# A change to a kernel

A Trainium2 kernel in raw Bass. Each change is traced through the code before it is run; then its result is given, and at the end why.

## The inputs

The reference program's inputs, by name, type and shape:

~~~text
L0_attn_x: float32 [8, 512, 128]
L0_attn_Wq: float32 [128, 128]
L0_attn_Wk: float32 [128, 128]
L0_attn_Wv: float32 [128, 128]
L0_attn_Wo: float32 [128, 128]
L0_attn_wA: float32 [128, 32]
L0_attn_wB: float32 [32, 128]
L0_attn_conv_w: float32 [128, 3]
L0_attn_beta_w: float32 [128, 16]
L0_attn_g_w: float32 [128, 16]
L0_attn_g_b: float32 [16]
L0_attn_qnorm_w: float32 [8]
L0_attn_knorm_w: float32 [8]
L0_ffn_keys: float32 [16, 128]
L0_ffn_w1: float32 [16, 512, 128]
L0_ffn_b1: float32 [16, 512]
L0_ffn_w2: float32 [16, 128, 512]
L0_ffn_b2: float32 [16, 128]
L0_ffn_rw: float32 [16, 128]
L0_ffn_rb: float32 [16]
L0_c: float32 [8, 128]
L0_wmod: float32 [128, 768]
L1_attn_W_in: float32 [128, 288]
L1_attn_w_conv: float32 [4, 1, 288]
L1_attn_b_conv: float32 [288]
L1_attn_theta: float32 [1, 1, 32, 4, 4]
L1_attn_decay_slopes: float32 [28]
L1_attn_anchor_slopes: float32 [4]
L1_attn_score_scale: float32 [32]
L1_attn_deriv_logits: float32 [3]
L1_attn_norm_scale: float32 [32]
L1_attn_W_re: float32 [16, 4]
L1_attn_W_im: float32 [16, 4]
L1_attn_W_out: float32 [128, 128]
L1_ffn_W_fc: float32 [512, 128]
L1_ffn_W_proj: float32 [128, 512]
L1_c: float32 [8, 128]
L1_wmod: float32 [128, 768]
~~~

## The kernel

This version passes the check below. Parts that the changes do not touch are left out, as marked.

~~~python
import itertools
import math
import numpy as np
import concourse.bass as bass
from concourse import mybir
from contextlib import ExitStack
F32, BF16 = mybir.dt.float32, mybir.dt.bfloat16
ACT, ALU, AX = mybir.ActivationFunctionType, mybir.AluOpType, mybir.AxisListType
B, T, D = 8, 512, 128
NT = T // 128
H, DH = 16, 8
G4 = 4
C = 16
NC = T // C
E, TOPK, F = 16, 4, 512
NF = F // 128
KH, HD, M = 32, 4, 4
# ... lines 18 to 20 left out
def const_columns():
    at = 0
    for name, width in (("ident", 128), ("block8", 128), ("gather", 8 * 128), ("spread", 8 * 128),
# ... lines 24 to 26 left out
                        ("rep4", 128), ("block4", 128)):
# ... lines 28 to 31 left out
def constants():
# ... lines 33 to 41 left out
    put("gather", g)
# ... lines 43 to 59 left out
    put("block4", p // 4 == q // 4)
    return c
class Event:
    def __init__(self, sem, times=1, rounds=None):
        self.sem, self.times, self.rounds = sem, times, rounds
# ... lines 65 to 78 left out
def semaphore_ranges(sems):
    runs = []
    for n in sorted(s.num for s in sems):
        if runs and runs[-1][-1] + 1 == n:
            runs[-1].append(n)
        else:
            runs.append([n])
# ... lines 86 to 89 left out
def places(nc, ctx, dram, names):
    w = {}
    for k in names:
        shape = list(dram["s_" + k].shape)
        w[k] = ctx.enter_context(nc.sbuf_tensor("s_" + k, shape, F32))[tuple(slice(None) for _ in shape)]
    return w
def load_small(nc, dram, w, label):
    loaded = nc.alloc_semaphore(label + "_small")
    with nc.Block() as block:
        @block.sync
        def _(sp):
# ... lines 101 to 134 left out
}
ORDER_END = {
    'pe': ('bwwwwbbbbbbbbbbbbwbbbbbbbbwbbbbbbbbbbbbbwwwbbwwwwbbbbbbwwbwwbwwbwbbrwwwbwwbwwbrwwbrbwwwwwwbwwbwwbwwb'
           'brwwwbbwwbrwbbrbbbbbwwbwwbwwbwwbbwbwwbwwbwwwwbbwbwwbwwwwwwbwbbwwwwwwwwwwwwwwbwwwwwbbwwbbwwwwwwwwwwww'
           'wwwwwwwwwwwbbwwwwwbbbbbbbbbwwbbwbbwbwbbbbbbbbbwwwwwbbbbbbbwwbbbbwwwbbbbbbbbbbwwwwbbbbbbwbbbbbbbbwbbb'
           'bbbbwwbbbbbbbwwbbbbbbbwwwwbbbbbbbbbwbbbbbwwwbbbbbbbwwbbbbbbbbbbbbwwwbbbbbwwwwwwwwwwbwwwwb'),
    've': ('bbbbbbbbbbbbbrbrbbrbbbbbbrbrbrrrrrrrrrbrbrbrrbrrrrbrbrbrbrrrbbbbbbbbbbbbbbbbbbbbbbbbbbbbbbbbbbbbbbbb'
           'bbbbbbbbbbbbbbbbbbbbbbbbbb'),
    'act': ('bbbbbbbbbbbbbbbbbbbbbbrrrrrrrbrbbbbbbbbbbbbbbbbbb'),
    'po': ('bbbbrbbbrrrrrrrrrrbrrrrbrbrbbbbbb'),
}
ROUTE_THEN_PLAN = 'r' * 25 + 'p' * 20
ORDER_C = {
    'pe': ('wwwwwwwwwwwwwwwwwwwwwwwwwwwwwwwwwwwwwwwwwwwwffffmfmfffmmmmmmmmmmmfmmmmfmffbmmmmmbmbbmbbmmmbfbbbmmmmm'
           'mmfbmffbmmmmbbmmbbmmmbfbbbmmmmmmmfbmffbmmmmbbmmbbmmmbfbbbmmmmmmmfbmffbmmmmbbmmbbmmmbfbbbmmmmmmmfbmff'
           'bmmmmbbmmbbmmmbfbbbmmmmmmmfbmffbmmmmbbmmbbmmmbbbbmmmmmmmbmmmmmbmbbmbbmmmbbbbmmmmmmbbbbbbbbbb'),
    've': ('ggggffdfkkkggggfkfkfffffgmmmmfmmmmmmmmmmggmggffffggfffmfmmmmgbmmmmmgbmmmmmmfbbbffbfmfffggmmmmfmmggmm'
           'mmbmmmmbmmssbbbsbmmssfgffgfsmmfffmmmmsfsssggmmmmbmssbsmmmmbbbmbmmssffgffgsmfffmmmmmsfsssggmmmbmmssbs'
           'mmmmbbbmbmmsfsfgffgsmfffmmmmmsfsssgmmmmmmbmmmbmsssmmbbbsbssmfmffmfmmfffmssssfmmmmmmbmmmbmsssmmbbbsbs'
           'smfmffmfmmfmssssmmmmmmbmmbmmbbbsbssmmsssmmmmssssssssbsssbsbbbsbsssssssssss'),
    'act': ('ffffffffffffffffffmffmmfmmmmfffffffffffffffmffmfmmbbmmmmffmfffffbfbfmffbffbbbbfbbbfffbmmmmfbbbmmmmmm'
           'bbfffffffffbfffbbbbffbbbfffbmmmmfbbbmmmmmbbmfffffffffbfffbbbbffbbbfffbmmmmfbbbmmmmmbbmfffffffffbfffb'
           'bbbffbbbfffbmmmmfbbbmmmmmmbbfffffffffbfffbbbbffbbbfffbmmmmfbbbmmmmmmbbfffffffffbfffbbbbffbbbfbmmmmbb'
# ... lines 158 to 165 stand in the diff
    while True:
        nc.tensor.matmul(out, square, square, start=True, stop=True, skip_group_check=True)
        yield
def wait_for(engine, event):
    engine.wait_ge(*event)
    return
    yield
def weave(order, **streams):
    for name in order:
        next(streams[name], None)
    for name, left in streams.items():
        if name != 'w':
            for _ in left:
                pass
def layer0_attention(nc, ps, xs, cst, wts, mods, dram, hrows, R):
    ctx = ExitStack()
    with ctx:
        def sb(name, shape, dt=F32):
            return ctx.enter_context(nc.sbuf_tensor("a_" + name, shape, dt))
        made = []
        def ev(name, n=1, rounds=None):
            made.append(ctx.enter_context(nc.semaphore("a_" + name)))
            return Event(made[-1], n, rounds)
        phase = Phase()
        def of_front(name, n=1):
            return ev(name, n, phase.fronts)
        def of_back(name, n=1):
            return ev(name, n, phase.backs)
        def con(name):
            lo, hi = CONST[name]
            return cst[:, lo:hi]
# ... lines 197 to 205 left out
        cut = [prep[:, T * i:T * i + T] for i in range(11)]
# ... lines 207 to 269 left out
        MJOBS = [(i, g, i) for i in range(NT) for g in range(G4)] + [(i, g, j) for i, j in PAIRS for g in range(G4)]
# ... lines 271 to 275 left out
        over = ev("over", 4)
        e_stats, e_mv, e_lnv, e_rstd, e_xn = of_front("stats", NT), of_front("mv", NT), of_front("lnv"), of_front("rstd"), of_front("xn", NT)
        e_xT, e_hT, e_proj, e_uA = of_front("xT"), of_front("hT"), of_front("proj", 7), of_front("uA")
        e_sq, e_sum, e_log, e_inv = of_front("sq", 3), of_front("sum", 3), of_front("log", 3), of_front("inv", 3)
# ... lines 280 to 303 left out
        e_tail, e_y, e_out, e_end = of_back("tail", 2 * NT + 1), of_back("y"), of_back("out"), of_back("end")
        V = RouteEvents(ev, phase.routes, phase.backs)
        rolled = (e_pk, e_pq, e_pm)
        e_edge, e_blank = ev("edge"), ev("blank", 2)
# ... lines 308 to 313 left out
        def of_last(event, k=None):
            sem, count = event(k)
            return sem, count - event.times
# ... lines 317 to 319 left out
        def _(sp):
            sp.wait_ge(*setup_pool(3))
            def front():
# ... lines 323 to 334 left out
            front()
            sp.wait_ge(*R.listed())
            for n in range(1, B + 1):
                next_phase(sp, *([e_out] if n >= 2 else []), *([V.into] if n >= 3 else [V.begun] if n == 2 else []))
                sp.dma_start(gate_row[:, :], dram["s_gate0"][:, n - 1, :]).then_inc(e_gate.sem, 16)
                if n < B:
                    front()
# ... lines 342 to 355 left out
        def _(po):
# ... lines 357 to 363 left out
            def front(over_back):
# ... lines 365 to 416 left out
            weave('', f=front(False))
            po.wait_ge(*setup_pool())
            next_phase(po, e_uU, e_uX, e_tS)
            weave(ORDER['po'], b=back(), f=front(True))
            for n in range(2, B):
                next_phase(po, e_uU, e_uX, e_tS, e_x, e_mulv)
                weave(ORDER_ROUTE['po'], b=back(), f=front(True), r=route_pool(nc, po, R, V, hrows))
            next_phase(po, e_uU, e_uX, e_tS, e_x, e_mulv)
            def blanks():
                po.wait_ge(*of_last(e_m))
                rows = blank.rearrange("p (f d) -> p f d", d=ROW)
                nc.gpsimd.memset(rows[:, :, 0:D], 0.0).then_inc(e_blank.sem, 1)
                nc.gpsimd.memset(rows[:, :, D:ROW], NOWHERE).then_inc(e_blank.sem, 1)
                yield
            weave(ORDER_END['po'], b=back(), r=itertools.chain(blanks(), route_pool(nc, po, R, V, hrows, pace=[e_max(8 + 2 * n) for n in range(16)])))
# ... lines 432 to 436 left out
        def _(act):
            nc.scalar.preload_act_table_set("natural_log_exp_and_others")
            def front(b, over_back):
# ... lines 440 to 463 left out
                act.wait_ge(*e_sum(0))
# ... lines 465 to 472 left out
                act.wait_ge(*e_sum(1))
# ... lines 474 to 490 left out
                act.wait_ge(*e_sum(2))
# ... lines 492 to 504 left out
            def back():
                def parts(two):
                    yield
                    act.wait_ge(*e_auxl())
                    for r in two:
# ... lines 510 to 569 left out
            weave('', f=front(slice(0, 1), False))
            next_phase(act, e_tokc)
            weave(ORDER['act'], b=back(), f=front(slice(1, 2), True))
            for n in range(2, B):
                next_phase(act, e_tokc, e_oT)
                weave(ORDER_ROUTE['act'], b=back(), f=front(slice(n, n + 1), True),
                      r=route_scalar(nc, act, ps, mods, R, V, slice(n - 2, n - 1)))
            next_phase(act, e_tokc, e_oT)
            weave(ORDER_END['act'], b=back(), r=route_scalar(nc, act, ps, mods, R, V, slice(B - 2, B - 1)))
# ... lines 579 to 583 left out
        def _(ve):
# ... lines 585 to 600 left out
            def front(tiles, over_back, routing=None):
# ... lines 602 to 755 left out
            def back(tiles, over_front):
# ... lines 757 to 886 left out
                nc.vector.tensor_tensor(xb, xb, yg.rearrange("p (t f) -> p t f", t=NT), ALU.add).then_inc(e_end.sem, 1)
# ... lines 888 to 892 left out
            weave('fff' + 'c' * 5, f=front(of_sample(0), False), c=constants())
            ve.wait_ge(*setup())
            next_phase(ve, e_mc)
            weave(ORDER_BEGIN['ve'], b=back(all_of(0), True), f=front(of_sample(1), True),
                  r=route_begin_vector(nc, ve, ps, R, V))
            for n in range(2, B):
                next_phase(ve, e_mc, e_end, *([V.into] if n >= 3 else [V.begun]))
                weave(ORDER_ROUTE['ve'], b=back(all_of(n - 1), True), f=front(of_sample(n), True, n - 1),
                      r=route_vector(nc, ve, xs, ps, R, V, of_sample(n - 2), rolled))
            next_phase(ve, e_mc, e_end, V.into)
# ... lines 903 to 906 left out
            weave(ORDER_END['ve'], b=back(all_of(B - 1), False),
# ... lines 908 to 910 left out
            ve.wait_ge(*e_end())
            ve.sem_inc(over.sem, 1)
        @block.tensor
        def _(pe):
            mm = nc.tensor.matmul
            def front(over_back, routing=False):
# ... lines 917 to 935 left out
                mm(ps[:, 3, :], con("block8"), sq[0], start=True, stop=True).then_inc(e_sum.sem, 1)
# ... lines 937 to 942 left out
                mm(ps[:, 3, :], con("block8"), sq[1], start=True, stop=True).then_inc(e_sum.sem, 1)
# ... lines 944 to 946 left out
                mm(ps[:, 1, :], con("block8"), sq[2], start=True, stop=True).then_inc(e_sum.sem, 1)
# ... lines 948 to 954 left out
                mm(ps[:, 3, :], con3("gather", 8)[:, 0, :], tS[:, 0, :], start=True, stop=False,
# ... lines 956 to 963 left out
                def distance(d):
# ... lines 965 to 971 left out
                    mm(dst, con3("gather", 8)[:, d % 8, :], src, start=d == 8, stop=d % 8 == 7,
# ... lines 973 to 1007 left out
                for kind, steps in QUADS:
# ... lines 1009 to 1016 left out
                    for t in range(NT):
                        for n in steps:
                            rows, at = slice(32 * (n // 2), 32 * (n // 2) + 32), at_odd if n % 2 else at_even
                            one, other = (bwt, at) if kind else (at, bwt)
                            last = mm(ps[:, n // 2, 128 * t:128 * t + 128], one[rows, t, :], other[rows, t, :], start=False,
# ... lines 1022 to 1025 left out
            def back():
# ... lines 1027 to 1093 left out
                for n in range(0, NJ, G4):
                    yield
                    i, _, j = MJOBS[n]
# ... lines 1097 to 1105 left out
                    rows = [slice(32 * g, 32 * g + 32) for g in range(G4)]
                    some = [slice(32 * g, 32 * g + 24) for g in range(G4)] if i != j else rows
# ... lines 1108 to 1114 left out
                    if i != j:
                        x = PAIRS.index((i, j))
                        for g in range(G4):
                            mm(banks[g], Rr[rows[g], 0, blk:blk + 128], Kxm[rows[g], :, x, :], start=False, stop=True,
                               skip_group_check=True).then_inc(e_s.sem, 1)
                        continue
                    for r in range(1, NB):
                        w, at0 = C * (NB - r), C * (r - 1)
                        for g in range(G4):
                            last = mm(banks[g][0:w, :, at0:at0 + C], Rr[rows[g], r, blk:blk + w],
                                      Km[rows[g], :, blk + at0:blk + at0 + C], start=False, stop=r == NB - 1,
# ... lines 1126 to 1157 left out
                def scores(k, group):
                    for lane, n in enumerate(group):
# ... lines 1160 to 1163 left out
                        elif lane == 0:
# ... lines 1165 to 1168 left out
                    for r in range(1, NB):
                        w = C * r
                        for lane, n in enumerate(group):
                            i, g, j = JOBS[n]
                            bank = ps[:, 4 + lane, :].rearrange("p (r i) -> p r i", r=4)
                            rows, blk = slice(32 * g, 32 * g + 32), 128 * i
                            if i == j:
                                last = mm(bank[0:w, :, w:w + C], Kr[rows, r - 1, blk:blk + w], Qm[rows, :, blk + w:blk + w + C],
                                          start=False, stop=r == NB - 1, skip_group_check=True)
                            elif r == 1:
                                last = mm(bank, rotated(PAIRS.index((i, j)))[rows, :], Qsm[rows, :, blk - 128:blk],
# ... lines 1180 to 1227 left out
            def gaps():
                return {"xT": e_yU(2), "back": e_yX(6), "log": e_yX(9), "count": e_yU(8), "turn": e_yX(16), "bias": e_yX(19)}
            phase.n = 0
            weave(ORDER_FIRST, f=front(False), w=warm(nc, ps[:, 7, 0:128], con("ident")))
            next_phase(pe, e_m)
            weave(ORDER_BEGIN['pe'], b=back(), f=front(True, False),
                  r=itertools.chain(wait_for(pe, gaps()["xT"]), route_begin_tensor(nc, pe, ps, R, V)))
            for n in range(2, B):
                next_phase(pe, e_tail)
                weave(ORDER_ROUTE['pe'], b=back(), f=front(True, True), r=route_tensor(nc, pe, ps, cst, R, V, gaps()))
            next_phase(pe, e_tail)
            weave(ORDER_END['pe'], b=back(), w=warm(nc, ps[:, 3, 0:128], con("ident")), r=route_tensor(nc, pe, ps, cst, R, V))
# ... lines 1240 to 1245 left out
ROW = D + 2
# ... lines 1247 to 1262 left out
def route_table(v):
# ... lines 1264 to 1269 left out
    for name, value in parts:
# ... lines 1271 to 1273 left out
        out.append(value)
# ... lines 1275 to 1277 left out
        self.sem, self.times = sem, times
# ... lines 1279 to 1290 left out
class Routing:
    def __init__(self, nc, ctx):
        def sb(name, shape, dt=F32):
            return ctx.enter_context(nc.sbuf_tensor("r_" + name, shape, dt))
# ... lines 1295 to 1302 left out
    def sent(self, samples):
        return self.scattered, samples * (16 * NT * TOPK)
# ... lines 1305 to 1318 left out
        self.sem, self.at, self.names, self.rounds = sem, at, names, rounds
    def __call__(self, k=-1):
        return self.sem, self.names * self.rounds() + self.at[k]
class RouteEvents:
# ... lines 1323 to 1326 left out
    TENSOR = ["xT", "back", "log", "count", "turn", "bias"]
    def __init__(self, ev, rounds=lambda: 0, loads=None):
        def steps(sem, names):
            at = {}
            for n, name in enumerate(names):
                at.setdefault(name, []).append(n + 1)
            return {name: Step(sem, where, len(names), rounds) for name, where in at.items()}
        by_vector = steps(ev("route_vector").sem, self.VECTOR)
        by_scalar = steps(ev("route_scalar").sem, self.SCALAR)
        by_tensor = steps(ev("route_tensor").sem, self.TENSOR)
# ... lines 1337 to 1343 left out
        self.xT, self.back, self.log, self.count, self.turn, self.bias = (
            by_tensor[x] for x in ("xT", "back", "log", "count", "turn", "bias"))
        self.begun, self.row = ev("route_begun", 5), ev("route_row")
        self.loaded = Event(ev("route_loaded").sem, 16 * 3, loads)
# ... lines 1348 to 1368 left out
def route_pool(nc, po, R, V, hrows, filled=False, pace=()):
# ... lines 1370 to 1407 left out
def route_vector(nc, ve, xs, ps, R, V, tile, free=()):
    def line(ap):
        return ap.rearrange("p a b -> p (a b)")
    count, within = R.counts[:, 0:E * NT], R.counts[:, E * NT:2 * E * NT]
# ... lines 1412 to 1452 left out
    nc.vector.tensor_tensor(R.rank, R.seq, R.const("before").unsqueeze(2).broadcast_to([128, NT, E]),
                            ALU.subtract).then_inc(V.rank.sem, 1)
# ... lines 1455 to 1467 left out
    ve.wait_ge(*V.count())
# ... lines 1469 to 1471 left out
    nc.vector.tensor_tensor_scan(line(R.cum), R.const("fresh"), count, 0.0, ALU.mult, ALU.add).then_inc(V.cum.sem, 1)
    yield
    ve.wait_ge(*V.cum(0))
    nc.vector.tensor_tensor(line(R.pos), line(R.cum), count, ALU.subtract).then_inc(V.cum.sem, 1)
# ... lines 1476 to 1518 left out
def route_tensor(nc, pe, ps, cst, R, V, gaps=None):
    mm = nc.tensor.matmul
# ... lines 1521 to 1547 left out
    gap("count")
    by_expert = R.chosen.rearrange("p n e -> p e n")
    mm(ps[:, 0, 0:E * NT], R.const("ones"), by_expert, start=True, stop=True, skip_group_check=True)
    mm(ps[:, 0, E * NT:2 * E * NT], R.const("below"), by_expert, start=True, stop=True,
       skip_group_check=True).then_inc(V.count.sem, 1)
# ... lines 1553 to 1566 left out
def layer0_experts(nc, dram, ps, xs, cst, mods, silu, G, hrows, yrows, early, R, ahead):
    ctx = ExitStack()
    with ctx:
        def sb(name, shape, dt=F32):
            return ctx.enter_context(nc.sbuf_tensor("b_" + name, shape, dt))
        def ev(name, n=1):
            return Event(ctx.enter_context(nc.semaphore("b_" + name)), n)
# ... lines 1574 to 1582 left out
        V = RouteEvents(ev)
        load, need, pages, end = sb("load", [128, E]), sb("need", [128, E]), sb("pages", [128, E]), sb("end", [128, E])
# ... lines 1585 to 1591 left out
        e_target = ev("target", PAGES)
        e_number, e_loaded, e_early = ev("number", 32), ev("loaded", 16 * E), ev("early", 16 * len(early))
        e_need, e_past, e_owner, e_first = ev("need", 5), ev("past", 5), ev("owner"), ev("first")
        e_hrow = [ev(f"hrow{i}") for i in range(DEEP)]
        e_kept = [ev(f"kept{i}") for i in range(DEEP)]
        e_turn, e_turned, e_stage = ev("turn", PAGES), ev("turned", PAGES), ev("stage", PAGES)
        e_hid, e_gelu, e_out, e_row = ev("hid", PAGES), ev("gelu", PAGES), ev("out", PAGES), ev("orow", PAGES)
        block = ctx.enter_context(nc.Block())
        @block.sync
        def _(sp):
# ... lines 1602 to 1621 left out
        def _(po):
            for _ in route_pool(nc, po, R, V, hrows, filled=True):
# ... lines 1624 to 1633 left out
        def _(act):
            for _ in route_scalar(nc, act, ps, mods, R, V, bass.ds(B - 1, 1)):
# ... lines 1636 to 1645 left out
        def _(ve):
            def plan():
# ... lines 1648 to 1657 left out
                nc.vector.tensor_tensor_scan(end[:, :], R.const("ones")[:, 0:E], pages[:, :], 0.0, ALU.mult, ALU.add).then_inc(e_need.sem, 1)
# ... lines 1659 to 1662 left out
                nc.vector.tensor_tensor(past[:, :, :], number[:, :].unsqueeze(2).broadcast_to([PAGE, 2, E]),
                                        end[:, :].unsqueeze(1).broadcast_to([PAGE, 2, E]), ALU.is_ge).then_inc(e_past.sem, 1)
# ... lines 1665 to 1683 left out
            weave(ROUTE_THEN_PLAN, r=routing, p=planning)
# ... lines 1685 to 1688 left out
            def weights(p):
# ... lines 1690 to 1692 left out
                if p + 1 < PAGES:
                    owners.append(ve.value_load(of_page(owner, p + 1), min_val=0, max_val=E - 1))
            def constants():
# ... lines 1696 to 1705 left out
                for n in range(2 * M):
                    yield
                    nc.vector.tensor_scalar(wb[:, n % 2, n // 2, :], wb[:, n % 2, n // 2, :],
                                            early["ns"][:, (n % 2) * M + n // 2:(n % 2) * M + n // 2 + 1], None,
# ... lines 1710 to 1733 left out
        def _(pe):
            mm = nc.tensor.matmul
            weave('w' * 7 + 'rwww' * 7 + 'w' * 80, r=route_tensor(nc, pe, ps, cst, R, V), w=warm(nc, ps[:, 7, 0:128], ident))
# ... lines 1737 to 1765 left out
            for j in range(4):
                gate_rows(nc, ps[:, GATE_BANKS[j], :], ahead.wide, ahead.wmod, j).then_inc(G.rows.sem, 1)
def layouts_layer1(v):
    def bd(wt):
        out = np.zeros((KH, HD, M, KH, HD), np.float32)
        for k in range(KH):
            out[k, :, :, k, :] = wt.reshape(HD, M, HD)
        return out.reshape(128, M, 128)
# ... lines 1774 to 1777 left out
    ns = v["L1_attn_norm_scale"].reshape(2, HD, M)
# ... lines 1779 to 1783 left out
    return {"s_win": wide(v["L1_attn_W_in"]), "s_taps": np.tile(taps[None], (128, 1, 1)),
            "s_wbd": np.stack([bd(v["L1_attn_W_re"]), bd(v["L1_attn_W_im"])], 1),
            "s_ns": np.tile(ns.transpose(1, 0, 2).reshape(HD, 2 * M), (KH, 1)),
            "s_bcv": bc[0:D], "s_bcg": bc[D:2 * D], "s_bcs": heads(bc[2 * D:]),
            "s_theta": v["L1_attn_theta"].reshape(KH * HD, M), "s_pos": heads(pos),
            "s_slope": heads(np.concatenate([v["L1_attn_decay_slopes"], v["L1_attn_anchor_slopes"]])),
            "s_sscale": heads(v["L1_attn_score_scale"]),
            "s_deriv": np.tile(v["L1_attn_deriv_logits"].reshape(1, 3), (128, 1)),
            "s_wout": v["L1_attn_W_out"], "s_fc": v["L1_ffn_W_fc"].T,
            "s_proj": v["L1_ffn_W_proj"].T.reshape(NF, 128, D).transpose(1, 0, 2)}
# ... lines 1794 to 1799 stand in the diff
    with ctx:
        def sb(name, shape, dt=F32):
            return ctx.enter_context(nc.sbuf_tensor("c_" + name, shape, dt))
        def ev(name, n=1):
            return Tally(nc.alloc_semaphore("c_" + name), n)
        def con(name):
            lo, hi = CONST[name]
            return cst[:, lo:hi]
        def tokens(ap):
            return ap.rearrange("p (t d) -> p t d", d=D)
        SCORE, VAL, GATE = slice(2 * D, 3 * D), slice(0, D), slice(D, 2 * D)
        XT, ZV, ZG, ZS, EVEN, SUM, MIX, ODD = range(8)
        stats, mv = sb("stats", [128, 2, NT, 6]), sb("mv", [128, 2, NT, 2])
        lnv, rstd, xn = sb("lnv", [128, 2, NT]), sb("rstd", [128, 2, NT]), sb("xn", [128, 2, NT, D])
        hT, wz = sb("hT", [128, 2, T]), wts["taps"]
        th, wb, sp0, der = ahead.th, wts["wbd"], sb("sp0", [128, 4]), sb("der", [128, 6])
        col, ones, timew = ahead.col, sb("ones", [128, T]), sb("timew", [128, T])
        wout, gate3 = sb("wout", [128, B, D]), sb("gate3", [128, B, D])
        sraw, sclip, prob, pw = sb("sraw", [128, T]), sb("sclip", [128, T]), sb("prob", [128, T]), sb("pw", [128, T])
        val, slope, curve, poly = sb("val", [128, T]), sb("lin", [128, T]), sb("curve", [128, T]), sb("poly", [128, T])
        frac, phase = sb("frac", [128, M, T]), sb("phase", [128, M, T])
        r1, fabs = frac, phase
        eg, sig, gate = sb("eg", [128, T]), sb("sig", [128, T]), sb("gate", [128, 2, T])
        sn, prod, num = sb("sn", [128, 2 * M, T]), sb("prod", [128, 2, T]), sb("num", [128, 2 * M, T])
        nsq = sb("nsq", [128, M, T])
# ... lines 1825 to 1836 stand in the diff
        e_stats1, e_mv1, e_lnv1, e_rstd1, e_xn1, e_xT1, e_hT1 = (ev(x, n) for x, n in (
            ("stats1", NT), ("mv1", NT), ("lnv1", 1), ("rstd1", 1), ("xn1", NT), ("xT1", 1), ("hT1", 1)))
        e_zs, e_zv, e_zg = ev("zs"), ev("zv"), ev("zg")
        e_sraw, e_clip, e_p, e_pw = ev("sraw"), ev("clip"), ev("p"), ev("pw")
        e_val, e_lin, e_curve, e_poly = ev("val"), ev("lin"), ev("curve"), ev("poly")
        e_ph, e_frac, e_abs, e_sin = ev("ph", M), ev("frac", M), ev("abs", M), ev("sin", 2 * M)
        e_eg, e_lg, e_sig, e_gate = ev("eg"), ev("lg"), ev("sig"), ev("gate")
        e_prod, e_num, e_nsq = ev("prod", 2 * M), ev("num", 2 * M), ev("nsq", 2 * M)
# ... lines 1845 to 1851 stand in the diff
        def _(sp):
            sp.wait_ge(*G.rows(1))
            for b in range(1, B):
                if b >= 2:
                    sp.wait_ge(*e_in(b - 2))
                ahead.load(sp, yrows, b)
            for b in range(B):
                sp.wait_ge(*e_end(b))
                sp.dma_start(out[b].rearrange("(t p) d -> p t d", p=128), xs[:, b * NT:b * NT + NT, :]).then_inc(stored, 16)
            sp.wait_ge(stored, 16 * B)
        @block.gpsimd
        def _(po):
            nc.gpsimd.memset(ones[:, :], 1.0).then_inc(s_gates.sem, 1)
            def scaled():
                po.wait_ge(*G.sign(1))
                nc.gpsimd.tensor_tensor(wout[:, :, :], wout[:, :, :], wts["wout"].unsqueeze(1).broadcast_to([128, B, D]),
                                        ALU.mult).then_inc(s_gates.sem, 1)
                yield
                nc.gpsimd.tensor_scalar(gate3[:, :, :], gate3[:, :, :], 1.0 / STEPS, None, ALU.mult).then_inc(s_gates.sem, 1)
            def front(b):
# ... lines 1872 to 1881 left out
                yield
                po.wait_ge(*e_p(b))
                if b == 0:
                    po.wait_ge(*s_time())
                if b:
                    po.wait_ge(*e_den(b - 1))
                    po.wait_ge(*e_poly(b - 1))
                nc.gpsimd.tensor_tensor(pw[:, :], prob[:, :], timew[:, :], ALU.mult).then_inc(e_pw.sem, 1)
            def middle(b):
                po.wait_ge(*e_den(b))
                if b:
                    po.wait_ge(*e_dsq(b - 1))
                nc.gpsimd.tensor_scalar(denm[:, :], den[:, :], 1e-4, None, ALU.max).then_inc(e_denm.sem, 1)
                yield
            def spikes(b):
                xb = xs[:, b * NT:b * NT + NT, :]
                po.wait_ge(*e_spk(b))
                if b == 0:
                    po.wait_ge(*s_gates())
                if b:
                    po.wait_ge(*e_end(b - 1))
                nc.gpsimd.tensor_tensor(tokens(ya[:, :]), tokens(cnt[:, :]), gate3[:, b:b + 1, :].broadcast_to([128, NT, D]),
                                        ALU.mult).then_inc(e_ya.sem, 1)
# ... lines 1905 to 1911 stand in the diff
            nc.scalar.activation(sp0[:, 0:1], wts["slope"], ACT.Abs).then_inc(s_soft.sem, 1)
            act.wait_ge(*s_soft(0))
            nc.scalar.activation(sp0[:, 1:2], sp0[:, 0:1], ACT.Exp, scale=-1.0).then_inc(s_soft.sem, 1)
            act.wait_ge(*s_soft(1))
            nc.scalar.activation(sp0[:, 2:3], sp0[:, 1:2], ACT.Ln, bias=1.0).then_inc(s_soft.sem, 1)
            act.wait_ge(*s_der(0))
            nc.scalar.activation(der[:, 0:3], wts["deriv"], ACT.Exp, bias=der[:, 3:4]).then_inc(s_der.sem, 1)
            def score(b):
                act.wait_ge(*e_zs(b))
                if b:
# ... lines 1922 to 1931 left out
            def front(b):
# ... lines 1933 to 1956 left out
                for m in range(M):
# ... lines 1958 to 1981 left out
                for m in range(M):
# ... lines 1983 to 1985 left out
            def middle(b):
# ... lines 1987 to 1989 left out
                for m in range(M):
                    if b:
                        act.wait_ge(*e_prod(b - 1, 2 * m + 1))
                    nc.scalar.activation(sn[:, 2 * m, :], fabs[:, m, :], ACT.Sin, bias=TURN / 4, scale=-TURN).then_inc(e_sin.sem, 1)
                    nc.scalar.activation(sn[:, 2 * m + 1, :], frac[:, m, :], ACT.Sin, scale=-TURN).then_inc(e_sin.sem, 1)
                nc.scalar.preload_act_table_set("natural_log_exp_and_others")
                yield
                act.wait_ge(*e_denm(b))
                if b:
                    act.wait_ge(*e_sum(b - 1))
                nc.scalar.activation(dsq[:, :], denm[:, :], ACT.Square, scale=float(np.sqrt(2 * HD * M * 1e-5 / HD))).then_inc(e_dsq.sem, 1)
                for n in range(2 * M):
                    yield
                    act.wait_ge(*e_num(b, n))
                    if n >= M:
                        act.wait_ge(*e_sum(b, n - M))
                    elif b:
                        act.wait_ge(*e_sum(b - 1, n + M))
                    nc.scalar.activation(nsq[:, n % M, :], num[:, n, :], ACT.Square).then_inc(e_nsq.sem, 1)
            def back(b):
                act.wait_ge(*e_sum(b))
                if b:
                    act.wait_ge(*e_rs(b - 1))
                nc.scalar.activation(lr[:, :], ps[:, SUM, :], ACT.Ln, scale=2.0 ** -FOLD / (2 * HD * M)).then_inc(e_lr.sem, 1)
                yield
                act.wait_ge(*e_lr(b))
                if b:
                    act.wait_ge(*e_yT(b - 1))
                nc.scalar.activation(rs[:, :], lr[:, :], ACT.Exp, bias=float(-0.5 * FOLD * np.log(2.0)),
                                     scale=-0.5).then_inc(e_rs.sem, 1)
# ... lines 2020 to 2033 left out
                for f in range(NF):
                    yield
                    act.wait_ge(*e_h(b, f))
                    if b:
                        act.wait_ge(*e_f(b - 1))
                    nc.scalar.activation(hid[:, f, :], ps[:, (EVEN, ODD)[f % 2], :], ACT.Relu).then_inc(e_rel.sem, 1)
                    yield
                    act.wait_ge(*e_rel(b, f))
                    nc.scalar.activation(hid[:, f, :], hid[:, f, :], ACT.Square).then_inc(e_hid.sem, 1)
# ... lines 2043 to 2049 stand in the diff
        def _(ve):
            nc.vector.tensor_reduce(der[:, 3:4], wts["deriv"], AX.X, ALU.max, negate=True).then_inc(s_der.sem, 1)
            ve.wait_ge(*s_gates(0))
            def derived():
                ve.wait_ge(*s_soft(2))
                nc.vector.tensor_scalar(sp0[:, 0:1], wts["slope"], 0.0, -1.0, ALU.max, ALU.mult).then_inc(s_soft.sem, 1)
                ve.wait_ge(*s_soft(3))
                nc.vector.tensor_tensor(sp0[:, 3:4], sp0[:, 0:1], sp0[:, 2:3], ALU.subtract).then_inc(s_soft.sem, 1)
                ve.wait_ge(*s_der(1))
                nc.vector.tensor_reduce(der[:, 4:5], der[:, 0:3], AX.X, ALU.add).then_inc(s_der.sem, 1)
# ... lines 2060 to 2062 left out
                nc.vector.tensor_scalar(der[:, 0:3], der[:, 0:3], der[:, 5:6], None, ALU.mult).then_inc(s_der.sem, 1)
                ve.wait_ge(*s_der(4))
                nc.vector.tensor_scalar(der[:, 3:4], der[:, 2:3], -1.0, None, ALU.mult).then_inc(s_der.sem, 1)
                yield
            def gates():
                for j in range(4):
                    ve.wait_ge(*G.rows(1, j))
                    nc.vector.tensor_copy(raw[:, j // 2, 4 * (j % 2):4 * (j % 2) + 4, :],
                                          ps[:, GATE_BANKS[j], :].rearrange("p (b d) -> p b d", d=D)).then_inc(G.copied.sem, 1)
                yield
# ... lines 2073 to 2089 stand in the diff
                ve.wait_ge(*e_in(b))
                if b:
                    ve.wait_ge(*e_mv(b - 1))
                for t in range(NT):
                    nc.vector.bn_stats(stats[:, 0, t, :], xs[:, b * NT + t, :]).then_inc(e_stats.sem, 1)
                yield
                ve.wait_ge(*e_stats(b))
                if b:
                    ve.wait_ge(*e_xn(b - 1))
                for t in range(NT):
# ... lines 2100 to 2107 left out
                for m in range(M):
# ... lines 2109 to 2118 left out
            def middle(b):
                ve.wait_ge(*e_pw(b))
                if b:
                    ve.wait_ge(*e_denm(b - 1))
                nc.vector.tensor_tensor_scan(den[:, :], ones[:, :], pw[:, :], 0.0, ALU.mult, ALU.add).then_inc(e_den.sem, 1)
# ... lines 2124 to 2128 left out
                for n in range(2 * M):
# ... lines 2130 to 2135 left out
                    elif b:
# ... lines 2137 to 2140 left out
                    if b:
                        ve.wait_ge(*e_mix(b - 1, n))
                        ve.wait_ge(*e_nsq(b - 1, n))
                    nc.vector.tensor_tensor_scan(num[:, n, :], ones[:, :], prod[:, n % 2, :], 0.0, ALU.mult,
                                                 ALU.add).then_inc(e_num.sem, 1)
            def back(b):
                xb = xs[:, b * NT:b * NT + NT, :]
                ve.wait_ge(*e_mix(b))
# ... lines 2149 to 2170 left out
                    ve.wait_ge(*e_xn1(b - 1))
                for t in range(NT):
                    nc.vector.bn_aggr(mv[:, 1, t, :], stats[:, 1, t, :]).then_inc(e_mv1.sem, 1)
                yield
                ve.wait_ge(*e_rstd1(b))
                if b:
                    ve.wait_ge(*e_xT1(b - 1))
                for t in range(NT):
                    nc.vector.tensor_scalar(xn[:, 1, t, :], xs[:, b * NT + t, :], mv[:, 1, t, 0:1], rstd[:, 1, t:t + 1],
                                            ALU.subtract, ALU.mult).then_inc(e_xn1.sem, 1)
# ... lines 2181 to 2208 stand in the diff
        def _(pe):
            mm = nc.tensor.matmul
            pe.wait_ge(*s_wz())
            def convolve(bank, cols):
                for s in range(TAPS):
                    last = mm(ps[:, bank, s:T], wz[:, TAPS - 1 - s, cols], hT[:, 0, 0:T - s], start=s == 0, stop=s == TAPS - 1)
                return last
            def front(b):
                pe.wait_ge(*e_xn(b))
                if b:
# ... lines 2219 to 2233 left out
                    pe.wait_ge(*e_gate(b - 1))
                convolve(ZG, GATE).then_inc(e_zg.sem, 1)
            def middle(b):
                for n in range(2 * M):
                    if n:
                        yield
                    pe.wait_ge(*e_num(b, n))
                    if b == 0 and n == 0:
                        pe.wait_ge(*G.copied(1))
                    if b:
                        pe.wait_ge(*e_yg(b - 1))
                    mm(ps[:, MIX, :], wb[:, n % 2, n // 2, :], num[:, n, :], start=n == 0,
                       stop=n == 2 * M - 1).then_inc(e_mix.sem, 1)
                    yield
                    pe.wait_ge(*e_nsq(b, n))
                    if b:
                        pe.wait_ge(*e_lr(b - 1))
                    mm(ps[:, SUM, :], con("block4"), nsq[:, n % M, :], start=n == 0, stop=False).then_inc(e_sum.sem, 1)
                yield
                pe.wait_ge(*e_dsq(b))
                mm(ps[:, SUM, :], con("block4"), dsq[:, :], start=False, stop=True).then_inc(e_sum.sem, 1)
            def back(b):
                pe.wait_ge(*e_yT(b))
                if b == 0:
                    pe.wait_ge(*s_gates())
                if b:
                    pe.wait_ge(*e_yn(b - 1))
                for t in range(NT):
                    last = mm(ps[:, EVEN, 128 * t:128 * t + 128], yT[:, 128 * t:128 * t + 128], wout[:, b, :], start=True,
                              stop=True, skip_group_check=True)
                last.then_inc(e_o.sem, 1)
# ... lines 2265 to 2290 left out
            weave(ORDER_C["pe"], w=warm(nc, ps[:, ZV, 0:128], con("ident")), f=each(front), m=each(middle), b=each(back))
INPUTS = {}
def prologue(nc, dram, ps, xs, cst, w, mods, silu, G):
    ctx = ExitStack()
    with ctx:
        def ev(name, n=1):
            return once(nc, "p_" + name, n)
# ... lines 2298 to 2302 left out
        e_ct, e_exp, e_silu, e_mod = ev("ct", 16), ev("exp"), ev("silu", 4), ev("mod")
        small = ["s_" + k for k in w]
        e_rest, e_kept = ev("rest", 16 * (2 + len(small))), ev("kept", 16 * 2)
        block = ctx.enter_context(nc.Block())
        @block.sync
        def _(sp):
# ... lines 2309 to 2320 left out
        def _(act):
# ... lines 2322 to 2324 left out
        def _(ve):
# ... lines 2326 to 2333 left out
            for j in range(4):
                ve.wait_ge(*G.rows(0, j))
                nc.vector.tensor_copy(raw[:, j // 2, 4 * (j % 2):4 * (j % 2) + 4, :],
                                      ps[:, j, :].rearrange("p (b d) -> p b d", d=D)).then_inc(G.copied.sem, 1)
            for _ in gate_signs(nc, ve, gates[:, :, :, :], raw[:, :, :, :], (gates[:, 0, :, :], gates[:, 1, :, :]), G, 0):
# ... lines 2339 to 2349 left out
        def _(pe):
            pe.wait_ge(*G.wide(0))
            pe.wait_ge(*G.wmod(0))
            for j in range(4):
                gate_rows(nc, ps[:, j, :], wide, wmod[:, 0, :], j).then_inc(G.rows.sem, 1)
# ... lines 2355 to 2360 left out
class Ahead:
    def __init__(self, nc, ctx):
        def sb(name, shape):
            return ctx.enter_context(nc.sbuf_tensor("d_" + name, shape, F32))
        self.got, self.th, self.col = sb("got", [128, 2, TOPK, NT, D]), sb("th", [128, M]), sb("col", [128, 2])
        take = pieces(self.got[:, 1, :, :, :].rearrange("p k t d -> p (k t d)"))
        self.wmod, self.wide = take(6 * D), take(B, 128)
        self.e_got = [Tally(nc.alloc_semaphore(f"d_got{i}"), 16 * TOPK) for i in range(2)]
        self.s_wz = once(nc, "d_wz", TAPS + 3 + 2 * M)
    def load(self, sp, yrows, b):
        planes = yrows[0:TOPK * B * T, :].rearrange("(k b t p) d -> b p k t d", k=TOPK, b=B, p=128)
        for k in range(TOPK):
            sp.dma_start(self.got[:, b % 2, k, :, :], planes[b][:, k, :, :]).then_inc(self.e_got[b % 2].sem, 16)
# ... lines 2374 to 2394 left out
class Gates:
    def __init__(self, nc):
        def ev(name, n):
            return Tally(nc.alloc_semaphore("g_" + name), n)
        self.wmod, self.wide, self.rows, self.copied, self.sign = ev("wmod", 16), ev("wide", 1), ev("rows", 4), ev("copied", 4), ev("sign", 4)
        self.stored = nc.alloc_semaphore("stored")
def program(nc, dram, out, rows):
    ctx = ExitStack()
    with ctx:
        ps = ctx.enter_context(nc.psum_tensor("ps", [128, 8, 512], F32))
# ... lines 2405 to 2410 left out
        with ExitStack() as ctx_a:
            w = places(nc, ctx_a, dram, ATTENTION_WEIGHTS)
            prologue(nc, dram, ps, xs, cst, w, mods, silu, G)
            layer0_attention(nc, ps, xs, cst, w, mods, dram, rows[0], R)
        early = places(nc, ctx, dram, LAYER1_WEIGHTS)
        ahead = Ahead(nc, ctx)
        layer0_experts(nc, dram, ps, xs, cst, mods, silu, G, *rows, early, R, ahead)
        layer1(nc, dram, ps, xs, cst, mods, G, out, rows[1], early, R, ahead)
# ... lines 2419 to 2434 left out
def kernel(**inputs):
# ... lines 2436 to 2444 left out
    rows = [nc.dram_tensor(f"rows_{x}", (n, w), F32, kind="Internal").ap()
            for x, n, w in (("h", ROWS, ROW), ("y", B * T * TOPK + PAGES * PAGE, D))]
    program(nc, dram, out, rows)
    r = run_bass_kernel_spmd(nc, [{"in_" + k: a for k, a in arrays.items()}], core_ids=[0])
    return r.results[0]["out_0"]
~~~

## The check

Each version is built for the chip and then run in the instruction-level simulator with its race detector on. The run must end, and the outputs must be finite and agree with the reference within bounds. A version can fail by a data race, a semaphore race, a deadlock, NaN or inf, wrong values, a read of memory that it has not written, or a refusal by the build. The simulator fills memory that was never written with NaN and refuses most reads of bytes that still belong to an earlier tile. The race detector takes semaphore waits and drains, with what follows from them, as order. Queue order serves between TensorE's matmuls and transposes, except in the row-tile case below; on another engine it does not order a compute instruction's write after an earlier compute instruction's read, whatever the distance. It also counts as data races, when nothing orders them, two engines on one PSUM bank and 32-partition quadrant, reads included; two matmuls from different row tiles of one tiling mode into one bank and quadrant; and two Pool instructions in which different Q7 cores both read or both write the same 16 partitions, the cores being counted from each operand's start partition. A wait on an engine's compute instruction covers its earlier compute instructions. Most reads of SBUF or PSUM bytes last written under another tensor's name are refused, padding included.

## Change 1, to the kernel above

~~~diff
--- before.py
+++ after.py
@@ -158,8 +158,8 @@
            'bmmmmmmbbbmbbbbbbbmbmbbbbbbbbbbbbbbb'),
     'po': ('fffkkmmfffmmfffmmfffmmssfffmmssfffmmssfffmmssfffmmssssssss'),
 }
-def each(stream, n=B):
-    for b in range(n):
+def each(stream, samples=range(B)):
+    for b in samples:
         yield from stream(b)
         yield
 def warm(nc, out, square):
@@ -1794,6 +1794,22 @@
 MAGIC = 1.5 * 2.0 ** 23
 TURN = 6.283185
 STEPS, DECAY, THRESHOLD = 5, 0.9, 1.0
+def spikes_of(y):
+    potential, count = 0.0, 0
+    for _ in range(STEPS):
+        potential = DECAY * potential + y - (THRESHOLD if potential > THRESHOLD else 0.0)
+        count += potential > THRESHOLD
+    return count
+def spike_levels():
+    levels = []
+    for n in range(1, STEPS + 1):
+        low, high = 0.0, 2.0 * THRESHOLD
+        while (low + high) / 2 not in (low, high):
+            middle = (low + high) / 2
+            low, high = (low, middle) if spikes_of(middle) >= n else (middle, high)
+        levels.append(low)
+    return levels
+LEVELS = spike_levels()
 FOLD = 12
 def layer1(nc, dram, ps, xs, cst, mods, G, out, yrows, wts, R, ahead):
     ctx = ExitStack()
@@ -1825,12 +1841,12 @@
         den, denm, dsq = sb("den", [128, T]), sb("denm", [128, T]), sb("dsq", [128, T])
         lr, rs, yg, yT = sb("lr", [128, T]), sb("rs", [128, T]), sb("yg", [128, T]), sb("yT", [128, T])
         hid, yn = sb("hid", [128, NF, T]), sb("yn", [128, T])
-        pot, neg, cnt, ya = sb("pot", [128, T]), sb("neg", [128, T]), sb("cnt", [128, T]), sb("ya", [128, T])
+        cnt, ya = sb("cnt", [128, T]), sb("ya", [128, T])
         got = ahead.got
         raw, sign = (sn[:, i:i + 4, :].rearrange("p (g h) (b d) -> p g (h b) d", g=2, d=D) for i in (0, 4))
         s_gates = once(nc, "c_gates", 3)
         e_got, s_wz = ahead.e_got, ahead.s_wz
-        e_comb, e_in = ev("comb", 3), ev("in")
+        e_comb, e_gated, e_in = ev("comb", 2), ev("gated"), ev("in")
         s_der, s_soft, s_time = once(nc, "c_der", 6), once(nc, "c_soft", 5), once(nc, "c_time")
         e_stats, e_mv, e_lnv, e_rstd, e_xn, e_xT, e_hT = (ev(x, n) for x, n in (
             ("stats", NT), ("mv", NT), ("lnv", 1), ("rstd", 1), ("xn", NT), ("xT", 1), ("hT", 1)))
@@ -1845,7 +1861,7 @@
         e_den, e_denm, e_dsq, e_mix, e_sum = ev("den"), ev("denm"), ev("dsq"), ev("mix", 2 * M), ev("sum", 2 * M + 1)
         e_lr, e_rs, e_yg, e_yT, e_o, e_x = ev("lr"), ev("rs"), ev("yg"), ev("yT"), ev("o"), ev("x")
         e_h, e_rel, e_hid, e_f, e_yn = ev("h", NF), ev("rel", NF), ev("hid", NF), ev("f"), ev("yn")
-        e_spk, e_pot, e_neg, e_ya, e_end = ev("spk", STEPS), ev("pot", STEPS - 1), ev("neg", STEPS - 1), ev("ya"), ev("end")
+        e_spk, e_ya, e_end = ev("spk", STEPS), ev("ya"), ev("end")
         stored = G.stored
         block = ctx.enter_context(nc.Block())
         @block.sync
@@ -1905,7 +1921,15 @@
                 yield
                 po.wait_ge(*e_ya(b))
                 nc.gpsimd.tensor_tensor(xb, xb, tokens(ya[:, :]), ALU.add).then_inc(e_end.sem, 1)
-            weave(ORDER_C["po"], k=scaled(), f=each(front), m=each(middle), s=each(spikes))
+            def gather(b):
+                rows = got[:, b % 2, :, :, :]
+                po.wait_ge(*e_comb(b - 1))
+                po.wait_ge(*e_got[b % 2](b // 2))
+                nc.gpsimd.tensor_tensor(rows[:, 0:2, :, :], rows[:, 0:2, :, :], rows[:, 2:4, :, :], ALU.add).then_inc(e_comb.sem, 1)
+                yield
+                po.wait_ge(*e_comb(b, 0))
+                nc.gpsimd.tensor_tensor(rows[:, 0, :, :], rows[:, 0, :, :], rows[:, 1, :, :], ALU.add).then_inc(e_comb.sem, 1)
+            weave(ORDER_C["po"], k=scaled(), g=each(gather, range(1, B)), f=each(front), m=each(middle), s=each(spikes))
         @block.scalar
         def _(act):
             nc.scalar.preload_act_table_set("natural_log_exp_and_others")
@@ -2043,7 +2067,7 @@
                 yield
                 act.wait_ge(*e_f(b))
                 if b:
-                    act.wait_ge(*e_pot(b - 1))
+                    act.wait_ge(*e_spk(b - 1))
                 nc.scalar.activation(yn[:, :], ps[:, EVEN, :], ACT.Copy, scale=-1.0).then_inc(e_yn.sem, 1)
             weave(ORDER_C["act"], f=each(front), m=each(middle), b=each(back))
         @block.vector
@@ -2073,17 +2097,18 @@
                 yield from gate_signs(nc, ve, sign, raw, (wout[:, :, :], gate3[:, :, :]), G, 1)
             def gather(b):
                 rows = got[:, b % 2, :, :, :]
-                ve.wait_ge(*e_got[b % 2](b // 2))
-                nc.vector.tensor_tensor(rows[:, 0:2, :, :], rows[:, 0:2, :, :], rows[:, 2:4, :, :], ALU.add).then_inc(e_comb.sem, 1)
-                yield
-                ve.wait_ge(*e_comb(b, 0))
-                nc.vector.tensor_tensor(rows[:, 0, :, :], rows[:, 0, :, :], rows[:, 1, :, :], ALU.add).then_inc(e_comb.sem, 1)
-                yield
-                ve.wait_ge(*e_comb(b, 1))
+                if b == 0:
+                    ve.wait_ge(*e_got[0](0))
+                    nc.vector.tensor_tensor(rows[:, 0:2, :, :], rows[:, 0:2, :, :], rows[:, 2:4, :, :], ALU.add).then_inc(e_comb.sem, 1)
+                    yield
+                    ve.wait_ge(*e_comb(0, 0))
+                    nc.vector.tensor_tensor(rows[:, 0, :, :], rows[:, 0, :, :], rows[:, 1, :, :], ALU.add).then_inc(e_comb.sem, 1)
+                    yield
+                ve.wait_ge(*e_comb(b))
                 nc.vector.tensor_tensor(rows[:, 0, :, :], rows[:, 0, :, :], wts["gate1"][:, b:b + 1, :].broadcast_to([128, NT, D]),
-                                        ALU.mult).then_inc(e_comb.sem, 1)
-                yield
-                ve.wait_ge(*e_comb(b))
+                                        ALU.mult).then_inc(e_gated.sem, 1)
+                yield
+                ve.wait_ge(*e_gated(b))
                 xb = xs[:, b * NT:b * NT + NT, :]
                 nc.vector.tensor_tensor(xb, xb, rows[:, 0, :, :], ALU.add).then_inc(e_in.sem, 1)
             def front(b):
@@ -2181,28 +2206,12 @@
             def spikes(b):
                 ve.wait_ge(*e_yn(b))
                 if b:
-                    ve.wait_ge(*e_neg(b - 1))
-                    ve.wait_ge(*e_spk(b - 1))
-                nc.vector.scalar_tensor_tensor(pot[:, :], yn[:, :], DECAY, yn[:, :], ALU.mult, ALU.add).then_inc(e_pot.sem, 1)
-                yield
-                ve.wait_ge(*e_yn(b))
-                if b:
                     ve.wait_ge(*e_ya(b - 1))
-                nc.vector.tensor_scalar(cnt[:, :], yn[:, :], -THRESHOLD, None, ALU.is_lt).then_inc(e_spk.sem, 1)
-                for s in range(STEPS - 1):
-                    yield
-                    ve.wait_ge(*e_pot(b, s))
-                    if s:
-                        ve.wait_ge(*e_spk(b, s))
-                    nc.vector.scalar_tensor_tensor(neg[:, :], (neg if s else yn)[:, :], -THRESHOLD, pot[:, :], ALU.is_lt,
-                                                   ALU.add).then_inc(e_neg.sem, 1)
-                    yield
-                    ve.wait_ge(*e_neg(b, s))
-                    if s < STEPS - 2:
-                        nc.vector.scalar_tensor_tensor(pot[:, :], neg[:, :], DECAY, yn[:, :], ALU.mult,
-                                                       ALU.add).then_inc(e_pot.sem, 1)
-                    ve.wait_ge(*e_spk(b, s))
-                    nc.vector.scalar_tensor_tensor(cnt[:, :], neg[:, :], -THRESHOLD, cnt[:, :], ALU.is_lt,
+                nc.vector.tensor_scalar(cnt[:, :], yn[:, :], -LEVELS[0], None, ALU.is_lt).then_inc(e_spk.sem, 1)
+                for n in range(1, STEPS):
+                    yield
+                    ve.wait_ge(*e_spk(b, n - 1))
+                    nc.vector.scalar_tensor_tensor(cnt[:, :], yn[:, :], -LEVELS[n], cnt[:, :], ALU.is_lt,
                                                    ALU.add).then_inc(e_spk.sem, 1)
             weave(ORDER_C["ve"], g=each(gather), d=derived(), k=gates(), f=each(front), m=each(middle), b=each(back), s=each(spikes))
         @block.tensor
~~~

### Trace

1. The hunks in order.
- `each(stream, samples=range(B))`: iterates over a given list of samples instead of a count.
- New `spikes_of`, `spike_levels`, `LEVELS`: host-side Python giving five float thresholds.
- `pot` and `neg` buffers removed; `cnt` and `ya` stay.
- `e_comb` goes from 3 to 2 per sample; new `e_gated`, 1 per sample.
- `e_pot` and `e_neg` removed; `e_spk` keeps 5.
- Pool gets `gather(b)` for b = 1..7 as stream `g`, touching `got` and `e_comb`.
- ScalarE's `yn` write waits on `e_spk(b - 1)` instead of `e_pot(b - 1)`.
- Vector `gather` does the two sums only for b = 0, then gating and the add into `xs`.
- Vector `spikes` becomes five compares against `-LEVELS[n]`.
- No hunk changes the entries of `ORDER_C`. The `'po'` entry is visible as context, and the `'ve'` entry is printed whole.

2. `each` and levels. Default calls give range(8), as before. `each(gather, range(1, B))` gives 1..7. `spike_levels` bisects until the midpoint equals an end, so it terminates. `spikes_of` on the host follows the removed recurrence: pot = 0.9·pot + y − reset, then a count when above 1. The immediates are floats. The count is nondecreasing in y where the bisection is valid. Could rounding move a count near a level? Only for inputs extremely close to a level, so this is a small risk and not the main one.

3. Is the new compare legal? `scalar_tensor_tensor(cnt, yn, -LEVELS[n], cnt, is_lt, add)` has two SBUF inputs, both starting at partition 0 and both F32. The first write to `cnt` is the `tensor_scalar`, and each later one waits on `e_spk(b, n - 1)`. `yn` holds the negated value, so yn < −level means y > level. This holds.

4. `yn` reuse: ScalarE overwrites `yn` for sample b after `e_spk(b - 1)`, whose last count comes from the last compare of that sample. All five readers are on VectorE, and a wait on an engine's instruction covers earlier ones. `cnt` reuse waits on `e_ya(b - 1)`, incremented by Pool's read of `cnt`. Both are ordered.

5. `e_comb` has increments from two engines. Sample 0 gives 2 from VectorE. Pool's gather(1) starts with `po.wait_ge(*e_comb(b - 1))`, which is `e_comb(0)`, so its increments follow. Vector gating of sample b waits `e_comb(b)`. No mixed meeting of counts appears. On `got`, SP's load for b >= 2 waits `e_in(b - 2)`, which follows the gated read. This is closed as well.

6. When does Pool issue its `g` pieces? The call is `weave(ORDER_C["po"], k=scaled(), g=..., f=..., m=..., s=...)`. `weave` does `for name in order: next(streams[name], None)`, and only afterwards drains what is left. The Pool order is `'fffkkmmfffmmfffmmfffmmssfffmmssfffmmssfffmmssfffmmssssssss'`. It contains f, k, m and s, and no `g` anywhere. So gather(1) is created only in the drain loop, after every letter has been traced.

7. Position on the Pool queue: the order has 24 f letters, three per sample for eight samples. Front on Pool has printed `yield; po.wait_ge(*e_p(b))`, with lines 1872 to 1881 left out before it. The first `fff` covers front(0). After `kkmm`, the next `fff` runs into front(1), which issues `po.wait_ge(*e_p(1))` and then the `pw` write. Even if the hidden part split differently, 24 letters reach front(1) long before the drain. `mm` for sample 1 likewise waits `e_den(1)`.

8. Can `e_p(1)` be met without Pool's gather(1)? Follow it backwards.
- `prob` for sample 1 comes from the score chain. ScalarE's `score(b)` waits `e_zs(b)`.
- `zs` is PE work, and PE's `front(b)` begins with `pe.wait_ge(*e_xn(b))`.
- VectorE's `front(b)` begins with `ve.wait_ge(*e_in(b))` before `bn_stats`, and `xn` follows from that.
- `e_in(1)` is incremented by the add of `rows[:, 0]` into `xs`, after `e_gated(1)`, whose producer waits `e_comb(1)`.
- `e_comb(1)` needs four increments. Sample 0 on VectorE gives two, and the other two are in Pool's gather(1).

9. So Pool waits on `e_p(1)` at its front(1), and the increments that would release it sit later on the same in-order Pool queue. VectorE stops at `ve.wait_ge(*e_comb(1))` in its own gather(1). Its order opens with `ggggffdfkkkgggg`: the first four g letters use up sample 0 and end it (three in-function yields plus the one in `each` make four). The fifth starts gather(1) and blocks VectorE there. Even the rest of sample 0 beyond that point on VectorE does not proceed. ScalarE and PE then run dry. Nothing else increments `e_comb`.

10. Earlier still on Pool: `kk` is `scaled()`, which waits `G.sign(1)`. Those signs come from VectorE's k letters. The first three k letters precede `gggg`, and the fourth k comes after the block. Whether `gate_signs` finishes in the first three is left out. Pool sticks in any case, at `kk`, at the first `mm` waiting `e_den(0)`, or at front(1). `e_den(0)` itself is Vector `middle(0)`, issued after VectorE's blocked g. So Pool's first unmet wait is probably there, and its `g` is still behind.

11. Remaining place: the `'ve'` letters for spikes. Old `spikes` had 9 yields plus one, ten letters per sample; the new one has 4 plus one, five. The s letters run `ss`, `s`, `ss`, `s`, `s`, `sss` before the next `ssbs`, which is ten for one period of six b letters. With five used per sample, the eleventh s starts spikes(2) and waits `e_yn(2)` after only 13 b letters, while back(2) appears to need up to the 18th. `yn(2)` needs `xn1` from that back. This is a second circular wait that would stop the program even with Pool's stream placed well.

12. Do race or memory faults come earlier? Sample 0's gather has its waits (`e_got[0](0)`, `e_comb(0, 0)`, `e_comb(0)`, `e_gated(0)`), and nothing unwritten is read. SBUF use shrinks by two buffers. No build rule is touched by the Pool adds, which are F32 SBUF operands.

13. Weighing: the orderings added are complete pair by pair, but the Pool queue places the producer of `e_comb(1)` behind waits that depend on it, on every schedule. The stale spike letters add another cycle later. The forecast is that the run stops with engines waiting on each other.

Verdict before the run: it deadlocks (chance of passing: 3 in 100).

### Result

The version deadlocked.

~~~text
DeadlockException: Deadlock detected!
simulate(): machine quiescent with 24 timeline(s) still parked — deadlock:
  core 0 I-27736: parked on SemWait { wait: SyncWait { sync_type: semaphore, id: 208, ant_name: Some("c_in"), wait_mode: sem_ge_imm, wait_value: Some(2), wait_reg: None }, receive_overhead_ns: 0 }
  core 0 I-27789: parked on SemWait { wait: SyncWait { sync_type: semaphore, id: 107, ant_name: Some("g_sign"), wait_mode: sem_ge_imm, wait_value: Some(8), wait_reg: None }, receive_overhead_ns: 35 }
  core 0 I-28013: parked on SemWait { wait: SyncWait { sync_type: semaphore, id: 178, ant_name: Some("c_frac"), wait_mode: sem_ge_imm, wait_value: Some(1), wait_reg: None }, receive_overhead_ns: 8 }
  core 0 I-29050: parked on SemWait { wait: SyncWait { sync_type: semaphore, id: 210, ant_name: Some("c_comb"), wait_mode: sem_ge_imm, wait_value: Some(4), wait_reg: None }, receive_overhead_ns: 7 }
[cut]
~~~

## Trying a fix

Steps 6 and 9 to 11 found it: VectorE parks on "c_comb" at 4, Pool likely on "g_sign" at 8, "c_in" at 2 follows; the list is cut. Pool needs early `g` letters, and the 've' order must lose those of removed `gather` and `spikes` pieces.

~~~diff
--- before.py
+++ after.py
@@ -157,6 +157,11 @@
            'bbbffbbbfffbmmmmfbbbmmmmmmbbfffffffffbfffbbbbffbbbfffbmmmmfbbbmmmmmmbbfffffffffbfffbbbbffbbbfbmmmmbb'
            'bmmmmmmbbbmbbbbbbbmbmbbbbbbbbbbbbbbb'),
-    'po': ('fffkkmmfffmmfffmmfffmmssfffmmssfffmmssfffmmssfffmmssssssss'),
+    'po': ('ggfffkkmmggggfffmmggfffmmggfffmmssggfffmmssggfffmmssfffmmssfffmmssssssss'),
 }
+def thinned(order, letter, kept):
+    turn = itertools.count()
+    return "".join(x for x in order if x != letter or kept(next(turn)))
+ORDER_C['ve'] = thinned(ORDER_C['ve'], 'g', lambda n: n < 4 or n % 4 > 1)
+ORDER_C['ve'] = thinned(ORDER_C['ve'], 's', lambda n: n % 2 == 1)
 def each(stream, samples=range(B)):
     for b in samples:
~~~

Pool now issues gather(1) before any wait on VectorE's later work, and each later gather before the front two samples behind it. VectorE keeps 18 `g` and 40 `s` letters, so gating, the add into `xs` and each compare stay where they stood. The load of sample b needs only `e_in(b - 2)`. The risk is a cycle through left-out waits of the Pool front, or a count that the level compares round differently. Chance of passing: 85 in 100.

The patched version passed the check.

The run confirms the two order edits together; neither was run alone, and the patched version was not run on a chip. It cures the fault and keeps the change. The forecast's "each later gather before the front two samples behind it" is false for gather(2), which follows front(0) and precedes front(1). Front(1) on Pool now queues behind gather(2) and gather(3), and so behind their loads. The placement rests partly on left-out fronts.

## Why change 1 failed

The rule comes from `weave` plus the message: an engine stopped at a wait issues nothing later in its stream, and a stream with no letter is issued only after the whole order string. Before the change, VectorE made all the sums itself, with four `g` letters per sample, so each `c_comb` increment stood ahead of the wait for it on one queue. A chip would hang too; the Trainium skill's page on debugging hangs names unsatisfiable semaphore waits as a cause (not run).

The trace in hindsight. The forecast was right, and steps 6 and 9 decided it.

Step 9, "Pool waits on `e_p(1)` at its front(1)": false for this run; Pool never gets there, since its printed wait for `g_sign` 8 is at the first `k`.

Step 10, "Pool's first unmet wait is probably there" (meaning `e_den(0)`): false, again the first `k`. That step left `gate_signs` open; the message settles it: the `k` letters before the block are not enough. So the cycle of this run is that VectorE, at `c_comb` 4, waits for Pool's gather(1), while Pool, at `g_sign` 8, waits for VectorE's later `k` letters, with gather(1) behind that wait.

Step 11's second cycle recounts: 13 `b` precede the eleventh `s`, and 48 `b` make six per sample. It rests on the left-out body of `back` and was not run in isolation. The patched version drops every other `s` letter along with the extra `g` letters and does not show the fault.

To carry over. When a stream moves to another engine or its number of yields changes while a hand-written issue order stays fixed, replay the order letter by letter on every engine and check that no producer stands, on its own queue, behind a wait that depends on it, directly or through other engines.
